# A change to a kernel

A Trainium2 kernel in raw Bass. Each change is traced through the code before it is run; then its result is given, and at the end why.

## The inputs

The reference program's inputs, by name, type and shape:

~~~text
x: float32 [32, 64, 128]
ctx_1024: float32 [32, 1601, 128]
mask_BxS2_bf1: bool [32, 1601]
L0_xattn_self_out_w: float32 [128, 128]
L0_xattn_self_out_b: float32 [128]
L0_xattn_cross_in_w: float32 [384, 128]
L0_xattn_cross_in_b: float32 [384]
L0_xattn_cross_out_w: float32 [128, 128]
L0_xattn_cross_out_b: float32 [128]
L0_xattn_ln1_g: float32 [128]
L0_xattn_ln1_b: float32 [128]
L0_xattn_ln2_g: float32 [128]
L0_xattn_ln2_b: float32 [128]
L0_xattn_ln3_g: float32 [128]
L0_xattn_ln3_b: float32 [128]
L0_xattn_ffn_w1: float32 [512, 128]
L0_xattn_ffn_b1: float32 [512]
L0_xattn_ffn_w2: float32 [128, 512]
L0_xattn_ffn_b2: float32 [128]
L0_attn_Wq: float32 [128, 128]
L0_attn_Wk: float32 [128, 128]
L0_attn_Wv: float32 [128, 128]
L0_attn_Wo: float32 [128, 128]
L0_attn_fmq_w: float32 [16, 16]
L0_attn_fmq_b: float32 [16]
L0_attn_fmk_w: float32 [16, 16]
L0_attn_fmk_b: float32 [16]
L0_attn_rms_w: float32 [16]
L0_ffn_Wr: float32 [128, 8]
L0_ffn_br: float32 [8]
L0_ffn_W1: float32 [8, 128, 192]
L0_ffn_b1: float32 [8, 192]
L0_ffn_W2: float32 [8, 192, 128]
L0_ffn_b2: float32 [8, 128]
L1_xattn_Wq: float32 [1024, 128]
L1_xattn_Wkv: float32 [2048, 128]
L1_xattn_Wout: float32 [128, 1024]
L1_xattn_b_out: float32 [128]
L1_attn_wq: float32 [128, 128]
L1_attn_bq: float32 [128]
L1_attn_wk: float32 [128, 128]
L1_attn_bk: float32 [128]
L1_attn_wv: float32 [128, 128]
L1_attn_bv: float32 [128]
L1_attn_wg: float32 [128, 128]
L1_attn_bg: float32 [128]
L1_attn_wo: float32 [128, 128]
L1_attn_bo: float32 [128]
L1_attn_wd: float32 [16, 128]
L1_attn_bd: float32 [16]
L1_attn_gamma: float32 [128]
L1_attn_beta: float32 [128]
L1_ffn_Wr: float32 [128, 8]
L1_ffn_br: float32 [8]
L1_ffn_W1: float32 [8, 128, 512]
L1_ffn_b1: float32 [8, 512]
L1_ffn_W2: float32 [8, 128, 512]
L1_ffn_b2: float32 [8, 512]
L1_ffn_W3: float32 [8, 512, 128]
L1_ffn_b3: float32 [8, 128]
~~~

## The kernel

This version passes the check below. Parts that the changes do not touch are left out, as marked.

~~~python
from contextlib import ExitStack
import numpy as np
import concourse.bass as bass
from concourse import mybir
P = 128
B, L, D = 32, 64, 128
S = 1601
PAIRS = B // 2
G = 4
GROUPS = PAIRS // G
H = 16
HD = D // H
HP = H // 2
LH = 8
LD = D // LH
XD = 64
HR = 32
HV = HD + 1
# ... lines 19 to 113 left out
def build(nc, A, out, stages=STAGES):
    ctx = ExitStack()
    with ctx:
        c = Shared()
        c.nc, c.A, c.out = nc, A, out
        c.sem = lambda name: ctx.enter_context(nc.semaphore(name))
        sb = lambda name, shape, dt=F32: ctx.enter_context(nc.sbuf_tensor(name, shape, dt))
        c.ps = ctx.enter_context(nc.psum_tensor("banks", [P, 8, 512], F32))
# ... lines 122 to 126 left out
        c.xT = sb("xT", [P, PAIRS + 1, D])
# ... lines 128 to 144 left out
        def C(name, a=0, b=None):
            s, n = C_AT[name]
            return c.c[:, s + a:s + (n if b is None else b)]
        c.W, c.R, c.C = W, R, C
# ... lines 149 to 168 left out
    before = []
    for m in parts:
        m.before, before = before, m.after
# ... lines 172 to 203 left out
    def f32(self, *shape):
        n = int(np.prod(shape))
        v = self.c.arena[:, self.at:self.at + n]
        self.at += n
        assert self.at <= self.c.ARENA, self.at
        if len(shape) > 1:
            names = "abcdef"[:len(shape)]
            v = v.rearrange(f"p ({' '.join(names)}) -> p {' '.join(names)}", **dict(zip(names[1:], shape[1:])))
        return v
# ... lines 213 to 223 left out
def spread(ap, n, axis=2):
    if axis == 2:
        return ap.unsqueeze(2).to_broadcast([P, ap.shape[1], n])
    return ap.unsqueeze(1).to_broadcast([P, n, ap.shape[1]])
def setup(c):
# ... lines 229 to 236 left out
    def pool(eng):
        eng.memset(c.xT[:, PAIRS, :], 0.0).then_inc(constant, 1)
# ... lines 239 to 243 left out
    m.after = [(c.loaded, 64), (constant, 5)]
# ... lines 245 to 249 left out
def wait_if(eng, sem, value):
    if value > 0:
        eng.wait_ge(sem, value)
class Norm:
# ... lines 254 to 264 left out
    def dve(self, eng, g, src, dst, wait=None):
# ... lines 266 to 274 left out
        for j in range(G):
            if j == 0:
                eng.wait_ge(self.s_rstd, g + 1)
            eng.tensor_scalar(dst(j), src(j), self.mv[:, j, 0:1], self.rstd[:, j, :], ALU.subtract,
                              ALU.mult).then_inc(last, 1)
        if self.affine:
            for j in range(G):
                eng.wait_ge(self.s_n, nth(g, j))
                eng.tensor_tensor(dst(j), dst(j), self.c.R(self.affine[0]), ALU.mult).then_inc(self.s_g, 1)
# ... lines 284 to 286 left out
    def act(self, eng, g):
# ... lines 288 to 290 left out
        eng.activation(self.rstd[:, :, 0], self.log, ACT.Exp, scale=-0.5).then_inc(self.s_rstd, 1)
class Norms:
# ... lines 293 to 306 left out
    def pool(self, eng):
        for g in range(GROUPS):
            r = slice(g * G, g * G + G)
            eng.wait_ge(self.s_mv, g * G + G)
            eng.tensor_tensor(self.var[:, r], self.mv[:, r, 1], self.c.eps[:].to_broadcast([P, G]), ALU.add).then_inc(self.s_var, 1)
            eng.wait_ge(self.s_var, g + 1)
            eng.tensor_tensor(self.rstd[:, r], self.var[:, r], self.c.power[:].to_broadcast([P, G]),
                              ALU.pow).then_inc(self.s_rstd, 1)
    def dve_apply(self, eng, g, src, dst):
        eng.wait_ge(self.s_rstd, g + 1)
        for i in range(g * G, g * G + G):
            eng.tensor_scalar(dst(i), src(i), self.mv[:, i, 0:1], self.rstd[:, i:i + 1], ALU.subtract,
                              ALU.mult).then_inc(self.ready, 1)
class Turn:
    def __init__(self, c, name):
        self.c = c
        self.ps, self.ready = c.sem(f"{name}_psum"), c.sem(f"{name}_ready")
    def pe(self, eng, g, src, bank, made):
        for j in range(G):
            eng.wait_ge(made, nth(g, j))
            eng.transpose(bank(j), src(j), self.c.C("ident")).then_inc(self.ps, 1)
    def act(self, eng, g, bank, dst, **kw):
        for j in range(G):
            eng.wait_ge(self.ps, nth(g, j))
            eng.activation(dst(j), bank(j), ACT.Identity if kw else ACT.Copy, **kw).then_inc(self.ready, 1)
class HeadMix:
    def __init__(self, c, k, name):
        self.c = c
        self.spread = k.f32(G, 2, H * L)
        self.pt = k.f32(G, 2 * 512)
        self.vals = k.f32(G, 2 * D)
        n = lambda s: c.sem(f"{name}_{s}")
        self.s_spread, self.s_vps, self.s_vals, self.s_scores = n("keys_spread"), n("values_psum"), n("values"), n("scores")
        self.s_ptps, self.s_pt, self.s_o = n("probs_turned_psum"), n("probs_turned"), n("heads_psum")
    def pool_spread(self, eng, g, keysT, made):
        c = self.c
        for j in range(G):
            eng.wait_ge(made, nth(g, j))
            for b in range(2):
                eng.tensor_tensor(self.spread[:, j, b, :].rearrange("p (h q) -> p h q", h=H),
                                  spread(keysT(j)[:, b * L:(b + 1) * L], H, 1), spread(c.C("head8"), L),
                                  ALU.mult).then_inc(self.s_spread, 1)
    def pe_values(self, eng, g, xT, made, weight):
        c = self.c
        for j in range(G):
            eng.wait_ge(made, nth(g, j))
            for b in range(2):
                for h2 in range(2):
                    mm = eng.matmul(c.ps[h2 * L:(h2 + 1) * L, 2 * j + 1, b * D:(b + 1) * D],
                                    xT(j)[:, b * L:(b + 1) * L], weight, start=True, stop=True)
            mm.then_inc(self.s_vps, 1)
    def dve_values(self, eng, g):
        c = self.c
        for j in range(G):
            eng.wait_ge(self.s_vps, nth(g, j))
            half = c.C("half").unsqueeze(1).unsqueeze(3).to_broadcast([P, 2 * HP, 2, HD])
            v = lambda a: a.rearrange("p (x h d) -> p x h d", h=2, d=HD)
            eng.tensor_tensor(v(self.vals[:, j, :]), v(c.ps[:, 2 * j + 1, 0:2 * D]), half,
                              ALU.mult).then_inc(self.s_vals, 1)
# ... lines 366 to 376 left out
    def pe_turn(self, eng, g, probs, made, scores_read):
        c = self.c
        for j in range(G):
            eng.wait_ge(scores_read, nth(g, j))
            eng.wait_ge(made, nth(g, j))
            for hp in range(HP):
                mm = eng.transpose(c.ps[:, 2 * j + hp // 4, (hp % 4) * P:(hp % 4 + 1) * P],
                                   probs(j)[:, hp * P:(hp + 1) * P], c.C("ident"))
            mm.then_inc(self.s_ptps, 1)
    def act_turn(self, eng, g):
        c = self.c
        for j in range(G):
            eng.wait_ge(self.s_ptps, nth(g, j))
            eng.activation(self.pt[:, j, :].rearrange("p (x n) -> p x n", x=2), c.ps[:, 2 * j:2 * j + 2, :],
                           ACT.Copy).then_inc(self.s_pt, 1)
    def pe_mix(self, eng, g):
        c = self.c
        for j in range(G):
            eng.wait_ge(self.s_pt, nth(g, j))
            for b in range(2):
                for hp in range(HP):
                    mm = eng.matmul(c.ps[b * L:(b + 1) * L, 2 * j, hp * 2 * HD:(hp + 1) * 2 * HD],
                                    self.pt[:, j, hp * P + b * L:hp * P + (b + 1) * L],
                                    self.vals[:, j, b * D + hp * 2 * HD:b * D + (hp + 1) * 2 * HD],
                                    start=True, stop=True)
            mm.then_inc(self.s_o, 1)
def heads(ap, h=H):
    return ap.rearrange("p (h d) -> p h d", h=h)
def self_attention(c):
    m = Stage()
    k = Carver(c)
    N = PAIRS
    scale = D ** -0.5
    xn, on = c.o, c.y
    norms = Norms(c, k, "sa_pre")
    keys = k.f32(N, 2, 4, L)
# ... lines 413 to 424 stand in the diff
    QUAD = (0, 2, 1, 3)
    LAST = N + 6
    def pe(eng):
        def scores(i, y):
            bank = 2 * (i % 2)
            at = slice(y * 4 * L, (y + 1) * 4 * L)
            if y == 0:
# ... lines 432 to 438 stand in the diff
                for x in range(2):
                    h = slice(HR * (2 * y + x), HR * (2 * y + x) + HR)
                    mm = eng.matmul(c.ps[b * L:(b + 1) * L, bank + x, at], c.xT[h, i, b * L:(b + 1) * L],
                                    keys[h, i, b].rearrange("p h q -> p (h q)"), start=True, stop=True)
            mm.then_inc(s["half" if y == 0 else "scores"], 1)
        def turn(i):
            wait_if(eng, s["probs"], i)
            if i == 0:
                eng.wait_ge(s["xT"], GROUPS)
            eng.wait_ge(s["all_exps"], i + 1)
            eng.wait_ge(s["rest_exps"], i + 1)
# ... lines 450 to 456 stand in the diff
            eng.wait_ge(s["probs"], i + 1)
            wait_if(eng, s["heads"], i)
            if i == 0:
                eng.wait_ge(s["values"], 4 * GROUPS)
            for n in range(HP):
                hp = 2 * QUAD[n // 2] + n % 2
                for b in range(2):
                    mm = eng.matmul(c.ps[b * L:(b + 1) * L, 6, hp * 2 * HV:(hp + 1) * 2 * HV],
                                    pt[:, i % 2, n * P + b * L:n * P + (b + 1) * L],
                                    vals[:, i, b, hp].rearrange("p h d -> p (h d)"), start=True, stop=True)
            mm.then_inc(s["mixed"], 1)
        def turn_heads(g):
            eng.wait_ge(s["heads"], 4 * g + 4)
            wait_if(eng, s["yT"], g)
            for j in range(G):
                mm = eng.transpose(c.ps[:, 7, j * P:(j + 1) * P], on[:, g * G + j, :], c.C("ident"))
            mm.then_inc(s["oT_psum"], 1)
        def project(g):
            eng.wait_ge(s["oT"], g + 1)
            eng.matmul(c.ps[:, 7, :], c.C("ident"), grp(xn, g), start=True, stop=False, skip_group_check=True)
            eng.matmul(c.ps[:, 7, :], c.C("ident"), c.R("self_out_b").unsqueeze(1).to_broadcast([P, G, D]), start=False,
                       stop=False, skip_group_check=True)
            for j in range(G):
                mm = eng.matmul(c.ps[:, 7, j * D:(j + 1) * D], oT[:, j * P:(j + 1) * P], c.W("self_out"), start=False,
                                stop=True, skip_group_check=True)
            mm.then_inc(s["proj"], 1)
        def turn_out(g):
            eng.wait_ge(s["normed"], 4 * g + 4)
# ... lines 485 to 528 stand in the diff
            for b in range(2):
                for h2 in range(2):
                    r = slice(h2 * L, (h2 + 1) * L)
                    eng.activation(vals[r, g * G:(g + 1) * G, b, :, h2, 0:HD],
                                   c.ps[r, 6 + b, :].rearrange("p (j n e d) -> p j n e d", j=G, e=2, d=HD)[:, :, :, h2, :],
                                   ACT.Copy).then_inc(s["values"], 1)
        def copy_scores(i):
            bank = 2 * (i % 2)
            view = c.ps[:, bank:bank + 2, :].rearrange("p x (h q) -> p (x h) q", q=L)
            eng.wait_ge(s["sentinels"], 1)
# ... lines 539 to 546 stand in the diff
            eng.activation(heads(rest_e[:, i % 2, :]), rest[:, i % 2, :, 0:L], ACT.Exp, scale=scale)\
               .then_inc(s["rest_exps"], 1)
        def copy(i):
            eng.wait_ge(s["probs_psum"], i + 1)
# ... lines 551 to 579 stand in the diff
        for h2 in range(2):
            r = slice(h2 * L, (h2 + 1) * L)
# ... lines 582 to 587 stand in the diff
            eng.tensor_tensor(var, mv[:, :, 1], c.eps[:].to_broadcast([P, G]), ALU.add).then_inc(s["var"], 1)
            eng.wait_ge(s["var"], g + 1)
            eng.tensor_tensor(rstd, var, c.power[:].to_broadcast([P, G]), ALU.pow).then_inc(s["rstd"], 1)
    def dve(eng):
        norms.dve_stats(eng, lambda i: c.x[:, i, :])
        for g in range(GROUPS):
            norms.dve_apply(eng, g, lambda i: c.x[:, i, :], lambda i: xn[:, i, :])
        eng.memset(sc[:].rearrange("p g h n -> p (g h) n")[:, :, L:L + PAD], BIG).then_inc(s["sentinels"], 1)
        def top(i):
            eng.wait_ge(s["sentinels"], 1)
            eng.wait_ge(s["copied"], i + 1)
            for h in range(H):
                last = eng.max(m8[:, i % 2, h, :], sc[:, i % 2, h, :])
            last.then_inc(s["top8"], 1)
        def mark(i):
# ... lines 603 to 605 left out
            for h in range(H):
                last = eng.match_replace(rest[:, i % 2, h, :], m8[:, i % 2, h, :], sc[:, i % 2, h, :], GONE)
            last.then_inc(s["marked"], 1)
        def divide(i):
            view = c.ps[:, 6, 0:H * HV].rearrange("p (h e) -> p h e", e=HV)
            eng.wait_ge(s["mixed"], i + 1)
            eng.reciprocal(rden[:, i % 2, :], view[:, :, HD]).then_inc(s["recips"], 1)
            eng.wait_ge(s["recips"], i + 1)
            eng.tensor_tensor(heads(on[:, i, :]), view[:, :, 0:HD], spread(rden[:, i % 2, :], HD), ALU.mult)\
               .then_inc(s["heads"], 1)
        def measure(g):
            eng.wait_ge(s["proj"], g + 1)
            for j in range(G):
                eng.bn_stats(stats[:, j, :], c.ps[:, 7, j * D:(j + 1) * D]).then_inc(s["stats"], 1)
            for j in range(G):
                eng.wait_ge(s["stats"], nth(g, j))
                settle(c, eng)
                eng.bn_aggr(mv[:, j, :], stats[:, j, :]).then_inc(s["mean_var"], 1)
        def norm(g):
            eng.wait_ge(s["rstd"], g + 1)
            for j in range(G):
# ... lines 627 to 643 stand in the diff
    return m
def cross_attention_0(c):
    m = Stage()
    scale = HD ** -0.5
    VW = KT * H * HV + HR
    k = Carver(c)
    ctxT = k.f32(2, S)
    kf = k.f32(S)
    kh, kl = k.bf16(S + 1), k.bf16(S + 1)
    k4 = k.bf16(2, 4, S + 1)
    v9 = k.f32(2, VW)
    pr = k.f32(4, 1024)
    qf, qt = k.f32(4, L), k.f32(4, L)
    qhi, qx = k.bf16(4, L), k.bf16(4, L)
# ... lines 658 to 686 left out
    def sp(eng):
# ... lines 688 to 692 left out
        def spread_keys(i, b, sh):
            if sh == 0:
                eng.wait_ge(k_split, i * 8 + 4 * b + 4)
            wait_if(eng, st_ps, i * 28 + 14 * b + 7 * sh - 21)
            eng.wait_ge(k4_preset[b], 1)
            for s in (2 * sh, 2 * sh + 1):
                for t, src in ((0, kh), (1, kl), (2, kh)):
                    for rt in range(2):
                        to, at = L * rt + 2 * HD * t, L * rt + 2 * HD * s
                        eng.dma_start(k4[to:to + 2 * HD, b, s, 0:S], src[at:at + 2 * HD, 0:S])\
                           .then_inc(k4_loaded[b][sh], 16)
        load_ctx(0, 0)
        load_ctx(0, 1)
        spread_keys(0, 0, 0)
        spread_keys(0, 0, 1)
        def body(i, more):
            if more:
                load_ctx(i + 1, 0)
            spread_keys(i, 1, 0)
            spread_keys(i, 1, 1)
            if more:
                load_ctx(i + 1, 1)
                spread_keys(i + 1, 0, 0)
                spread_keys(i + 1, 0, 1)
        pairs(eng, body)
    NDMA = 16 * 12
    def pool(eng):
        def split_keys(i, b):
            for n, (a, z) in enumerate(chunks):
# ... lines 722 to 725 left out
                eng.tensor_tensor(kh[:, a:z], kf[:, a:z], c.one[:].to_broadcast([P, z - a]), ALU.mult).then_inc(k_high, 1)
                eng.wait_ge(k_high, i * 8 + 4 * b + n + 1)
                eng.tensor_tensor(kl[:, a:z], kf[:, a:z], kh[:, a:z], ALU.subtract).then_inc(k_split, 1)
        def split_queries(i, b):
            n = i * 2 + b + 1
            eng.wait_ge(q_made, n)
            eng.tensor_tensor(flat(qhi), flat(qf), c.one[:].to_broadcast([P, 4 * L]), ALU.mult).then_inc(q_high, 1)
            eng.wait_ge(q_high, n)
            eng.tensor_tensor(flat(qt), flat(qhi), c.C("low").to_broadcast([P, 4 * L]), ALU.mult).then_inc(q_low, 1)
# ... lines 735 to 737 left out
            for r2 in range(2):
                eng.tensor_tensor(q4a[:, b, :, r2 * L:(r2 + 1) * L], qx,
                                  c.C("own")[:, r2:r2 + 1].unsqueeze(1).to_broadcast([P, 4, L]), ALU.mult).then_inc(q_spread, 1)
# ... lines 741 to 751 left out
    def pe(eng):
# ... lines 753 to 757 left out
        def keys(i, b, n):
# ... lines 759 to 763 left out
        def values(i, b, n):
            take_bank7((v_made, i * 8 + 4 * b + n + 1))
            for kt in range(4 * n, min(4 * n + 4, KT)):
                w = P if kt < KT - 1 else KL
                mm = eng.matmul(c.ps[0:w, 7, (kt % 4) * P:(kt % 4 + 1) * P], ctxT[:, b, kt * P:kt * P + w],
                                c.W("c_wv"), start=True, stop=True)
            mm.then_inc(v_ps, 1)
        def queries(i, b):
            take_bank7((q_made, i * 2 + b + 1))
            for s in range(4):
                mm = eng.matmul(c.ps[:, 7, s * L:(s + 1) * L], c.W("c_wq", s * P, (s + 1) * P),
                                c.xT[:, i, b * L:(b + 1) * L], start=True, stop=True)
# ... lines 776 to 810 left out
        def scores(i, v, st):
            b, sh = v // 2, v % 2
            at = 7 * v + st
            if st == 0:
                eng.wait_ge(q4b_made, unit_no(i, v) + 1)
            wait_if(eng, p_made, i * 28 + at - 1)
            bank = 2 + 2 * (at % 2)
            for t2 in range(2 if st < STEPS - 1 else 1):
                kt = 2 * st + t2
                w = P if kt < KT - 1 else KL
                for s2 in range(2):
                    for rt in range(2):
                        h = slice(rt * L, rt * L + L)
                        mm = eng.matmul(c.ps[0:w, bank + rt, t2 * 256 + s2 * P:t2 * 256 + (s2 + 1) * P],
                                        k4[h, b, 2 * sh + s2, kt * P:kt * P + w], q4b[h, v % 2, s2, :],
                                        start=True, stop=True)
            mm.then_inc(st_ps, 1)
        def mix(i, v, st):
            b, sh = v // 2, v % 2
            at = 7 * v + st
            eng.wait_ge(p_made, i * 28 + at + 1)
            if st == 0:
                wait_if(eng, o_masked, unit_no(i, v))
                if sh == 0:
                    eng.wait_ge(v_made, i * 8 + 4 * b + 4)
            tiles = [(t2, rt) for t2 in range(2 if st < STEPS - 1 else 1) for rt in range(2)]
            for a, z, first in ((0, 192, 0), (192, 256, 3)):
                for t2, rt in tiles:
                    x = 2 * t2 + rt
                    kt = 2 * st + t2
                    w = P if kt < KT - 1 else KL
                    e = kt * H * HV + (8 * sh + 4 * rt + first) * HV
                    mm = eng.matmul(c.ps[HR * x:HR * x + HR, 6, a:z], v9[0:w, b, e:e + HR],
                               pr[0:w, at % 4, rt * 512 + t2 * 256 + a:rt * 512 + t2 * 256 + z],
                               start=st == 0 and first == 0, stop=kt >= KT - 2, skip_group_check=True)
            if st == STEPS - 1:
                mm.then_inc(o_ps, 1)
        held["until"] = None
        for n in range(4):
            keys(0, 0, n)
        queries(0, 0)
        for n in range(4):
            values(0, 0, n)
        for n in range(4):
            keys(0, 1, n)
# ... lines 856 to 861 left out
        scores(0, 0, 0)
        scores(0, 0, 1)
        def body(i, more):
            for v in range(UNITS):
                b = v // 2
                here = lambda by: more or v + by < UNITS
                for st in range(STEPS):
# ... lines 869 to 873 left out
                    if st < 4:
                        n = st
                        if v % 2 == 0:
                            if here(2):
                                values(*((i, 1) if v == 0 else (i + 1, 0)), n)
# ... lines 879 to 895 left out
    def dve(eng):
# ... lines 897 to 912 left out
        def spread_max(i, v):
# ... lines 914 to 923 left out
            eng.tensor_tensor(o, c.C("shift").rearrange("p (h d) -> p h d", h=2).unsqueeze(1).to_broadcast([P, 4, 2, HD]),
                              mxs.unsqueeze(3).to_broadcast([P, 4, 2, HD]), ALU.mult).then_inc(l_made, 1)
# ... lines 926 to 929 left out
        def mask_mix(i, v):
            n = unit_no(i, v)
            eng.wait_ge(o_ps, n + 1)
            eng.tensor_tensor(om[:].rearrange("p h q -> p (h q)"), c.ps[:, 6, 0:4 * L], c.C("diag"),
                              ALU.mult).then_inc(o_masked, 1)
            eng.wait_ge(o_masked, n + 1)
            eng.tensor_reduce(s1, om[:, 0:3, :].rearrange("p h q -> p q h"), AX, ALU.add).then_inc(s1_made, 1)
        def final(i, v):
# ... lines 938 to 942 left out
            eng.tensor_tensor(c.o[r, i, b * L:(b + 1) * L], c.ps[r, 7, 0:L], rd[r, :], ALU.mult).then_inc(f_out, 1)
        eng.tensor_copy(unit, c.C("ident")).then_inc(unit_made, 1)
# ... lines 945 to 979 left out
    def act(eng):
        def keys(i, b, n):
# ... lines 982 to 985 left out
        def values(i, b, n):
            eng.wait_ge(v_ps, i * 8 + 4 * b + n + 1)
            eng.wait_ge(v_preset, 1)
            kts = min(4, KT - 4 * n)
            w = P if n < 3 else KL
            o = v9[0:w, b, 4 * n * H * HV:(4 * n + kts) * H * HV].rearrange("p (h e) -> p h e", e=HV)[:, :, 0:HD]
            s = c.ps[0:w, 7, 0:kts * P].rearrange("p (h e) -> p h e", e=HD)
            eng.activation(o, s, ACT.Copy).then_inc(v_made, 1)
        def exps(i, v, st):
            at = 7 * v + st
            eng.wait_ge(st_ps, i * 28 + at + 1)
            bank = 2 + 2 * (at % 2)
            w, n = (P, 512) if st < STEPS - 1 else (KL, 256)
            eng.activation(pr[0:w, at % 4, :].rearrange("p (x n) -> p x n", x=2)[:, :, 0:n], c.ps[0:w, bank:bank + 2, 0:n],
                           ACT.Exp, scale=scale).then_inc(p_made, 1)
# ... lines 1001 to 1020 left out
    m.after = [(f_out, PAIRS * UNITS)]
# ... lines 1022 to 1024 left out
def feed_forward(c):
# ... lines 1026 to 1030 left out
    turn = Turn(c, "ff_xT")
# ... lines 1032 to 1035 left out
    def pe(eng):
        for g in range(GROUPS):
            wait_if(eng, s["x_ready"], g * G)
            for j in range(G):
                eng.wait_ge(s["o_copied"], nth(g, j))
                eng.matmul(A_(j), oT[:, j, :], c.W("c_out"), start=True, stop=False)
                eng.matmul(A_(j), c.xT[:, g * G + j, :], c.C("ident"), start=False, stop=True).then_inc(s["proj"], 1)
            turn.pe(eng, g, rows(x2), B_, ln2.ready)
            eng.wait_ge(turn.ready, g * G + G)
# ... lines 1045 to 1083 left out
    m.after = [(s["x_ready"], PAIRS)]
    return m
def linear_attention(c):
    m = Stage()
    k = Carver(c)
    N = PAIRS
    xn, on = c.y, c.o
# ... lines 1091 to 1104 left out
    grp = lambda buf, g: buf[:, g * G:(g + 1) * G, :].rearrange("p i d -> p (i d)")
    by_head = lambda a: a.rearrange("p (h d) -> p h d", d=LD)
    def pe(eng):
        eng.matmul(c.ps[:, 0, 0:D], c.W("l_wq"), c.W("l_fq"), start=True, stop=True)
        eng.matmul(c.ps[:, 0, D:2 * D], c.W("l_wk"), c.W("l_fk"), start=True, stop=True).then_inc(s["fold_psum"], 1)
        for g in range(GROUPS):
# ... lines 1111 to 1114 left out
            mm.then_inc(s["turned"], 1)
        def project(g):
            if g == 0:
                eng.wait_ge(s["folded"], 3)
                eng.wait_ge(s["xT"], GROUPS)
            wait_if(eng, s["q_made"], 4 * g)
            eng.matmul(c.ps[:, 5, :], wq, grp(c.xT, g), start=True, stop=True).then_inc(s["q_psum"], 1)
            wait_if(eng, s["k_made"], 2 * g)
            eng.matmul(c.ps[:, 6, :], wk, grp(c.xT, g), start=True, stop=True).then_inc(s["k_psum"], 1)
# ... lines 1124 to 1127 left out
        def attend(g):
            eng.wait_ge(s["q_made"], 4 * g + 4)
            eng.wait_ge(s["k_made"], 2 * g + 2)
            for half in range(2):
                wait_if(eng, s["attn"], 4 * (g - 1) + 2 * half + 2)
# ... lines 1133 to 1142 left out
        def mix(g):
            eng.wait_ge(s["attn"], 4 * g + 4)
            eng.wait_ge(s["v_made"], g + 1)
            wait_if(eng, s["heads"], g)
            for j in range(G):
                for h in range(LH):
                    for b in range(2):
                        r = slice(b * L, (b + 1) * L)
                        to = j * D + h * LD
                        q = j * 2 * L + h % 2 * L
                        mm = eng.matmul(c.ps[r, 4, to:to + LD], at[r, g % 2, h // 2, q:q + L],
                                        v[r, g * G + j, h * LD:(h + 1) * LD], start=True, stop=True)
            mm.then_inc(s["mix"], 1)
# ... lines 1156 to 1162 left out
        eng.wait_ge(s["heads"], GROUPS)
# ... lines 1164 to 1175 left out
    def act(eng):
        eng.wait_ge(s["fold_psum"], 1)
        eng.activation(wq, c.ps[:, 0, 0:D], ACT.Copy).then_inc(s["folded"], 1)
        eng.activation(wk, c.ps[:, 0, D:2 * D], ACT.Copy).then_inc(s["folded"], 1)
        eng.activation(nbk, c.W("l_bk"), ACT.Copy, scale=-1.0).then_inc(s["folded"], 1)
        for g in range(GROUPS):
            eng.wait_ge(s["turned"], g + 1)
            eng.activation(grp(c.xT, g), c.ps[:, 4 + g, :], ACT.Copy).then_inc(s["xT"], 1)
# ... lines 1184 to 1186 left out
        for g in range(GROUPS):
# ... lines 1188 to 1193 left out
            for f, b in ((0, c.W("l_bk")), (1, nbk)):
                eng.activation(kf[:, g, f, :], c.ps[:, 6, :], ACT.Exp, scale=1.0 - 2.0 * f, bias=b).then_inc(s["k_made"], 1)
        eng.wait_ge(s["sums"], GROUPS)
        eng.activation(lg, ss, ACT.Ln, scale=1.0 / LD, bias=c.eps[:, 0:1]).then_inc(s["logs"], 1)
        eng.wait_ge(s["logs"], 1)
        eng.activation(rr, lg, ACT.Exp, scale=-0.5).then_inc(s["rstd"], 1)
        for g in range(GROUPS):
            eng.wait_ge(s["oT_psum"], g + 1)
            eng.activation(oT[:, g, :], c.ps[:, g, :], ACT.Copy).then_inc(s["oT"], 1)
    def pool(eng):
        norms.pool(eng)
    def dve(eng):
# ... lines 1206 to 1211 left out
        def values(g):
            eng.wait_ge(s["v_psum"], g + 1)
            eng.tensor_copy(grp(v, g), c.ps[:, 7, :]).then_inc(s["v_made"], 1)
        def masked(g):
            for r in range(4):
                eng.wait_ge(s["attn_psum"], 2 * g + r // 2 + 1)
                wait_if(eng, s["mix"], g - 1)
                eng.tensor_tensor(at[:, g % 2, r, :].rearrange("p (x q) -> p x q", q=L),
                                  c.ps[:, r, :].rearrange("p (x q) -> p x q", q=L), spread(c.C("causal"), 2 * G, 1),
                                  ALU.mult).then_inc(s["attn"], 1)
        def squares(g):
            eng.wait_ge(s["mix"], g + 1)
            eng.tensor_copy(grp(on, g), c.ps[:, 4, :]).then_inc(s["heads"], 1)
            eng.wait_ge(s["heads"], g + 1)
            wait_if(eng, s["sums"], g)
            eng.tensor_tensor(sq, grp(on, g), grp(on, g), ALU.mult).then_inc(s["squares"], 1)
# ... lines 1228 to 1236 left out
        for g in range(GROUPS):
# ... lines 1238 to 1242 left out
            eng.tensor_tensor(o, o, c.R("rms").unsqueeze(1).to_broadcast([P, G, D]), ALU.mult).then_inc(s["weighted"], 1)
        for g in range(GROUPS):
            eng.wait_ge(s["out_psum"], g + 1)
            eng.tensor_tensor(grp(c.x, g), c.ps[:, 4 + g, :], grp(c.x, g), ALU.add).then_inc(s["x_ready"], 1)
    m.engines = dict(pe=pe, dve=dve, act=act, pool=pool)
    m.after = [(s["x_ready"], GROUPS)]
    return m
def mixture(c, layer):
# ... lines 1251 to 1253 left out
    N = PAIRS
# ... lines 1255 to 1263 left out
    xn = k.f32(N, D)
# ... lines 1265 to 1278 left out
    xT = lambda g: c.xT[:, g * G:(g + 1) * G, :].rearrange("p i d -> p (i d)")
# ... lines 1280 to 1284 left out
    def pe(eng):
# ... lines 1286 to 1291 left out
        for g in range(GROUPS):
            eng.wait_ge(s["xT"], g + 1)
# ... lines 1294 to 1298 left out
        def hidden(g, u):
# ... lines 1300 to 1302 left out
            if layer == 1:
                eng.matmul(c.ps[:, n % 2, :], w1[:, w], xT(g), start=True, stop=True).then_inc(s["hidden_psum"], 1)
            else:
                bk = 2 * (n % 2)
                eng.matmul(c.ps[:, bk, :], w1[:, w], xT(g), start=True, stop=True)
                eng.matmul(c.ps[:, bk + 1, :], w2[:, w], xT(g), start=True, stop=True).then_inc(s["hidden_psum"], 1)
# ... lines 1309 to 1317 left out
        def biases(g):
            if g == 0:
                eng.wait_ge(s["comb"], 1)
                eng.transpose(c.ps[:, 7, 0:P], comb.rearrange("p i e -> p (i e)"), c.C("ident")).then_inc(s["combT_psum"], 1)
# ... lines 1322 to 1339 left out
    def act(eng):
        for g in range(GROUPS):
            eng.wait_ge(s["turned_psum"], g + 1)
            eng.activation(xT(g), c.ps[:, g, :], ACT.Copy).then_inc(s["xT"], 1)
        eng.wait_ge(s["shifted"], 1)
        eng.activation(ex.rearrange("p i e -> p (i e)"), lg.rearrange("p i e -> p (i e)"), ACT.Exp).then_inc(s["exps"], 1)
        def weights():
            eng.wait_ge(s["combT_psum"], 1)
            eng.activation(combT, c.ps[:, 7, 0:P], ACT.Copy).then_inc(s["combT"], 1)
# ... lines 1349 to 1360 left out
    def pool(eng):
        eng.wait_ge(s["mean_var"], N)
        eng.tensor_tensor(var, mv[:, :, 1], c.eps[:].to_broadcast([P, N]), ALU.add).then_inc(s["var"], 1)
        eng.wait_ge(s["var"], 1)
        eng.tensor_tensor(rstd, var, c.power[:].to_broadcast([P, N]), ALU.pow).then_inc(s["rstd"], 1)
    def dve(eng):
        eng.memset(pr[:, :, E:E + NS], BIG).then_inc(s["sentinels"], 1)
# ... lines 1368 to 1374 left out
        for i in range(N):
            eng.tensor_scalar(xn[:, i, :], c.x[:, i, :], mv[:, i, 0:1], rstd[:, i:i + 1], ALU.subtract,
                              ALU.mult).then_inc(s["normed"], 1)
        eng.wait_ge(s["logits"], 1)
        eng.tensor_tensor(lg, c.ps[:, 6, 0:N * E].rearrange("p (i e) -> p i e", e=E),
                          c.R(row).unsqueeze(1).to_broadcast([P, N, E]), ALU.add).then_inc(s["biased"], 1)
# ... lines 1381 to 1386 left out
        eng.wait_ge(s["exps"], 1)
        if layer == 1:
# ... lines 1389 to 1392 left out
            eng.tensor_tensor(pr[:, :, 0:E], ex, spread(sm, E), ALU.mult).then_inc(s["probs"], 1)
        eng.wait_ge(s["sentinels"], 1)
# ... lines 1395 to 1405 left out
        if layer == 1:
            eng.scalar_tensor_tensor(out=comb, in0=rest[:, :, 0:E], scalar=GONE / 2, in1=pr[:, :, 0:E], op0=ALU.is_le,
                                     op1=ALU.mult).then_inc(s["comb"], 1)
        else:
            eng.scalar_tensor_tensor(out=ex, in0=rest[:, :, 0:E], scalar=GONE / 2, in1=ex, op0=ALU.is_le,
                                     op1=ALU.mult).then_inc(s["chosen"], 1)
# ... lines 1412 to 1416 left out
            eng.tensor_tensor(comb, ex, spread(sm, E), ALU.mult).then_inc(s["comb"], 1)
# ... lines 1418 to 1435 left out
        for g in range(GROUPS):
            for e in range(E):
                if layer == 2:
                    for f in range(FT):
# ... lines 1440 to 1444 left out
                        eng.scalar_tensor_tensor(out=hT[:, n % NH, :], in0=c.ps[:, 2 * (n % 2) + 1, :],
                                                 scalar=c.W("m2_b2", n % units, n % units + 1), in1=gate[:, n % 2, :],
                                                 op0=ALU.add, op1=ALU.mult).then_inc(s["hidden"], 1)
# ... lines 1448 to 1452 left out
    m.after = [(s["out_added"], GROUPS * E), (s["bias_added"], GROUPS)]
# ... lines 1454 to 1456 left out
def queries_1(c):
# ... lines 1458 to 1460 left out
    xn = k.f32(G, D)
    pre, turn = Norm(c, k, "q1_pre"), Turn(c, "q1_xT")
# ... lines 1463 to 1481 left out
    def act(eng):
        for a, dst in ((0, c.fold), (1, c.foldv)):
            for q in range(4):
                eng.wait_ge(s["fold_psum"], 4 * a + q + 1)
                eng.activation(dst[:, 4 * q:4 * q + 4, :].rearrange("p (x h) d -> p h x d", h=2),
                               c.ps[:, 2 * q:2 * q + 2, 0:2 * D].rearrange("p h (x d) -> p h x d", x=2),
                               ACT.Copy).then_inc(s["folded"], 1)
# ... lines 1489 to 1491 left out
    def dve(eng):
        for g in range(GROUPS):
            pre.dve(eng, g, lambda j: c.x[:, g * G + j, :], rows(xn), wait=lambda j: wait_if(eng, turn.ready, g * G))
    m.engines = dict(sp=sp, pe=pe, dve=dve, act=act)
    m.after = [(turn.ready, PAIRS), (s["folded"], 8)]
    return m
def cross_attention_1(c):
    m = Stage()
    scale = XD ** -0.5
# ... lines 1501 to 1532 left out
    preset, unit_made, mask_turned, hidden = sem("preset"), sem("unit_made"), sem("mask_turned"), sem("mask_ready")
    ctx_high, ctx_split = sem("ctx_high"), sem("ctx_split")
    q_ps, q_high, q_low = sem("q_psum"), sem("q_high"), sem("q_low")
    scored, copied, peaks = sem("scores_psum"), sem("scores_copied"), sem("running_max")
    p_ps, mx_made, mx_high, mx_low, m_ps = (sem(f"max_{n}") for n in ("turned", "made", "high", "low", "spread"))
    shifted, exps, sums = sem("shifted"), sem("probs"), sem("probs_summed")
# ... lines 1539 to 1549 left out
    def sp(eng):
        eng.dma_start(rows8[0:B, 0:S], c.A["mask"]).then_inc(mask_loaded, 16)
        n = (KT - 1) * P
        eng.wait_ge(preset, 3)
# ... lines 1554 to 1561 left out
    def pool(eng):
        eng.memset(ctxn[:, :, (KT - 1) * P:KT * P], 0.0).then_inc(preset, 1)
        eng.memset(ch[:, :, S:SP], 0.0).then_inc(preset, 1)
        eng.memset(cl[:, :, S:SP], 0.0).then_inc(preset, 1)
        def split(bt, n):
# ... lines 1567 to 1570 left out
            eng.tensor_tensor(ch[:, b, a:z], ctxT[:, a:z], c.one[:].to_broadcast([P, z - a]), ALU.mult).then_inc(ctx_high, 1)
            eng.wait_ge(ctx_high, SPLIT * bt + n + 1)
            eng.tensor_tensor(cl[:, b, a:z], ctxT[:, a:z], ch[:, b, a:z], ALU.subtract).then_inc(ctx_split, 1)
        def add(v, j):
            a, z = tile_pairs[j][1:]
            tiles = st[:, v % 2, a:z, :]
            eng.wait_ge(exps, v * NP + j + 1)
# ... lines 1578 to 1598 left out
    def pe(eng):
# ... lines 1600 to 1604 left out
        def scores(n):
            v, kt = n // KT, n % KT
            bt, b, half = v // 2, v // 2 % 2, v % 2
            if kt == 0:
                eng.wait_ge(q_low, bt // 2 * 4 + 2 * half + 2)
                eng.wait_ge(ctx_split, SPLIT * bt + SPLIT)
            wait_if(eng, copied, n - SB + 1)
            q = slice(half * QU, half * QU + QU)
            w = slice(kt * P, kt * P + P)
            o = c.ps[:, n % SB, 0:QU]
            i = bt // 2 % 2
            eng.matmul(o, ch[:, b, w], qh[:, i, b, q], start=True, stop=False)
            eng.matmul(o, ch[:, b, w], ql[:, i, b, q], start=False, stop=False)
            eng.matmul(o, cl[:, b, w], qh[:, i, b, q], start=False, stop=True).then_inc(scored, 1)
# ... lines 1619 to 1632 left out
        def mix(n):
            v, kt = n // KT, n % KT
            b = v // 2 % 2
            if kt == 0:
                eng.wait_ge(ctx_loaded[b], (v // 4 + 1) * 32)
                wait_if(eng, u_made, v - 1)
            eng.wait_ge(exps, v * NP + kt // 2 + 1)
            eng.matmul(c.ps[:, R_MIX + v % 2, :], ctxn[:, b, kt * D:(kt + 1) * D], st[:, v % 2, kt, :],
                       start=kt == 0, stop=kt == KT - 1).then_inc(mixed, 1)
# ... lines 1642 to 1705 left out
    def dve(eng):
        def running_max(n):
# ... lines 1708 to 1710 left out
            eng.wait_ge(copied, n + 1)
# ... lines 1712 to 1736 left out
        def project(v):
# ... lines 1738 to 1740 left out
            for t in range(TU):
# ... lines 1742 to 1748 left out
                eng.scalar_tensor_tensor(out=acc[:, b, :], in0=c.ps[:, R_SMALL, t * P:t * P + D], scalar=rden[:, v % 2, t:t + 1],
                                         in1=before, op0=ALU.mult, op1=ALU.add).then_inc(y_added, 1)
# ... lines 1751 to 1764 left out
        eng.tensor_scalar(rows[0:B, 0:S], rows[0:B, 0:S], -1.0, -NOTHING, ALU.add, ALU.mult).then_inc(hidden, 1)
        eng.wait_ge(hidden, 3)
        eng.tensor_scalar(first_acc, c.R("x_b"), c.C("half")[:, 0:1], None, ALU.mult).then_inc(bias_ready, 1)
        eng.tensor_copy(unit, c.C("ident")).then_inc(unit_made, 1)
# ... lines 1769 to 1797 left out
    def act(eng):
        def copy(n):
            v, kt = n // KT, n % KT
            eng.wait_ge(scored, n + 1)
            wait_if(eng, mixed, n - 2 * KT + 1)
            if v >= 2:
                eng.wait_ge(sums, (v - 2) * NP + max(kt // 2, 1))
            eng.activation(st[:, v % 2, kt, :], c.ps[:, n % SB, :], ACT.Identity, bias=hide[:, kt, v // 2:v // 2 + 1])\
               .then_inc(copied, 1)
# ... lines 1807 to 1840 left out
    m.after = [(out_made, B)]
    return m
def rotary_attention(c):
    m = Stage()
    k = Carver(c)
    N = PAIRS
    xn, qT, gate, on = c.fold, c.foldv, c.y, c.o
# ... lines 1848 to 1850 left out
    keys = k.f32(N, 2, 4, L)
# ... lines 1852 to 1854 left out
    dd, sc, pt = k.f32(2, H * L), k.f32(2, H * L), k.f32(2, 2 * 512)
# ... lines 1856 to 1864 left out
    grp = lambda buf, g: buf[:, g * G:(g + 1) * G, :].rearrange("p i d -> p (i d)")
    by_head = lambda a: a.rearrange("p (h d) -> p h d", d=HD)
    four = lambda row: row.unsqueeze(1).to_broadcast([P, G, D])
    LAST = N + 11
# ... lines 1869 to 1873 left out
    def pe(eng):
# ... lines 1875 to 1892 left out
        def values(g):
            wait_if(eng, s["values"], 4 * g)
            for j in range(G):
                for b in range(2):
                    at = (j % 2) * 2 * D + b * D
                    for h2 in range(2):
                        mm = eng.matmul(c.ps[h2 * L:(h2 + 1) * L, 6 + j // 2, at:at + D],
                                        c.xT[:, g * G + j, b * L:(b + 1) * L], c.W("a_wv"), start=True, stop=True)
            mm.then_inc(s["values_psum"], 1)
# ... lines 1902 to 1923 left out
        def scores(i, y):
            bank = 2 * (i % 2)
# ... lines 1926 to 1946 left out
        def turn(i):
            eng.wait_ge(s["exps"], i + 1)
            eng.wait_ge(s["probs"], i)
            if i == 0:
                eng.wait_ge(s["decay_e"], 1)
            for hp in range(HP):
                mm = eng.transpose(c.ps[:, 4 + hp // 4, (hp % 4) * P:(hp % 4 + 1) * P], sc[:, i % 2, hp * P:(hp + 1) * P],
                                   c.C("ident"))
            mm.then_inc(s["probs_psum"], 1)
        def mix(i):
            eng.wait_ge(s["probs"], i + 1)
            wait_if(eng, s["heads"], i)
            if i == 0:
                eng.wait_ge(s["values"], 4 * GROUPS)
            for n in range(HP):
                hp = 2 * QUAD[n // 2] + n % 2
                for b in range(2):
                    mm = eng.matmul(c.ps[b * L:(b + 1) * L, 6, hp * 2 * HV:(hp + 1) * 2 * HV],
                                    pt[:, i % 2, n * P + b * L:n * P + (b + 1) * L],
                                    vals[:, i, b, hp].rearrange("p h d -> p (h d)"), start=True, stop=True)
            mm.then_inc(s["mixed"], 1)
# ... lines 1968 to 2014 left out
    def act(eng):
# ... lines 2016 to 2019 left out
        def spread_keys(g):
            eng.wait_ge(s["rotated"], g + 1)
            for h in range(4):
                eng.activation(keys[:, g * G:(g + 1) * G, :, h, :].rearrange("p i b q -> p (i b) q"),
                               kT[:, g % 2, :].rearrange("p (x q) -> p x q", q=L), ACT.Copy,
                               scale=c.C("head4")[:, h:h + 1]).then_inc(s["keys"], 1)
        def evict_values(g):
            eng.wait_ge(s["preset"], 3)
            eng.wait_ge(s["values_psum"], g + 1)
            for x in range(2):
                at = g * G + 2 * x
                for h2 in range(2):
                    r = slice(h2 * L, (h2 + 1) * L)
                    eng.activation(vals[r, at:at + 2, :, :, h2, 0:HD].rearrange("p i b h d -> p (i b h) d"),
                                   c.ps[r, 6 + x, :].rearrange("p (n e d) -> p n e d", e=2, d=HD)[:, :, h2, :],
                                   ACT.Copy).then_inc(s["values"], 1)
# ... lines 2036 to 2048 left out
        eng.activation(flat, flat, ACT.Identity, bias=c.one[:, 0:1]).then_inc(s["decay_e1"], 1)
# ... lines 2050 to 2052 left out
        eng.activation(flat, flat, ACT.Exp, scale=-8.0 * LN2, bias=c.dec[:, 0:1]).then_inc(s["decay_x"], 1)
        eng.wait_ge(s["decay_x"], 1)
        eng.activation(flat, flat, ACT.Ln, scale=-1.0, bias=c.one[:, 0:1]).then_inc(s["decay"], 1)
# ... lines 2056 to 2058 left out
        def exps(i):
            eng.wait_ge(s["shifted"], i + 1)
            eng.activation(sc[:, i % 2, :], sc[:, i % 2, :], ACT.Exp).then_inc(s["exps"], 1)
        def copy(i):
            eng.wait_ge(s["probs_psum"], i + 1)
            wait_if(eng, s["mixed"], i - 1)
            eng.activation(pt[:, i % 2, :].rearrange("p (x n) -> p x n", x=2), c.ps[:, 4:6, :], ACT.Copy)\
               .then_inc(s["probs"], 1)
# ... lines 2067 to 2098 left out
    def dve(eng):
# ... lines 2100 to 2122 left out
        def shift(i):
            bank = 2 * (i % 2)
            view = c.ps[:, bank:bank + 2, :].rearrange("p x (h q) -> p (x h) q", q=L)
# ... lines 2126 to 2130 left out
        def divide(i):
            view = c.ps[:, 6, 0:H * HV].rearrange("p (h e) -> p h e", e=HV)
            eng.wait_ge(s["mixed"], i + 1)
            eng.reciprocal(rden[:, i % 2, :], view[:, :, HD]).then_inc(s["recips"], 1)
            eng.wait_ge(s["recips"], i + 1)
            eng.tensor_tensor(heads(on[:, i, :]), view[:, :, 0:HD], spread(rden[:, i % 2, :], HD), ALU.mult)\
               .then_inc(s["heads"], 1)
# ... lines 2138 to 2153 left out
        def scale(g):
# ... lines 2155 to 2183 left out
    m.after = [(s["x_ready"], GROUPS)]
# ... lines 2185 to 2270 left out
~~~

## The check

Each version is built for the chip and then run in the instruction-level simulator with its race detector on. The run must end, and the outputs must be finite and agree with the reference within bounds. A version can fail by a data race, a semaphore race, a deadlock, NaN or inf, wrong values, a read of memory that it has not written, or a refusal by the build. The simulator fills memory that was never written with NaN and refuses most reads of bytes that still belong to an earlier tile.

## Change 1, to the kernel above

~~~diff
--- before.py
+++ after.py
@@ -413,12 +413,12 @@
     vals = k.f32(N, 2, HP, 2, HV)
     sc, rest = k.f32(2, H, L + PAD), k.f32(2, H, L + PAD)
     m8 = k.f32(2, H, 8)
-    all_e, rest_e, pt = k.f32(2, H * L), k.f32(2, H * L), k.f32(2, 2 * 512)
+    all_e, rest_e, pt = k.f32(3, H * L), k.f32(2, H * L), k.f32(2, 2 * 512)
     rden = k.f32(2, H)
     oT = k.f32(G * D)
     stats, mv, var, rstd = k.f32(G, 6), k.f32(G, 2), k.f32(G), k.f32(G)
     s = {n: c.sem(f"sa_{n}") for n in (
-        "preset", "sentinels", "turned", "xT", "keys", "values_psum", "values", "half", "scores", "copied", "all_exps",
+        "preset", "sentinels", "turned", "xT", "keys", "first_keys", "values_psum", "values", "half", "scores", "copied", "all_exps",
         "top8", "marked", "rest_exps", "probs_psum", "probs", "mixed", "recips", "heads", "oT_psum", "oT", "proj", "stats",
         "mean_var", "var", "rstd", "normed", "yT_psum", "yT")}
     grp = lambda buf, g: buf[:, g * G:(g + 1) * G, :].rearrange("p i d -> p (i d)")
@@ -432,7 +432,10 @@
                 wait_if(eng, s["copied"], i - 1)
                 wait_if(eng, s["all_exps"], i - 1)
                 eng.wait_ge(s["xT"], i // G + 1)
-                eng.wait_ge(s["keys"], 4 * (i // G) + 4)
+                if i < G:
+                    eng.wait_ge(s["first_keys"], 4)
+                else:
+                    eng.wait_ge(s["keys"], 4 * (i // G))
             else:
                 eng.wait_ge(s["half"], i + 1)
             for b in range(2):
@@ -450,7 +453,7 @@
             for n in range(HP):
                 o = c.ps[:, 4 + n // 4, (n % 4) * P:(n % 4 + 1) * P]
                 r = slice(n * P, (n + 1) * P)
-                eng.matmul(o, all_e[:, i % 2, r], c.C("ident"), start=True, stop=False)
+                eng.matmul(o, all_e[:, i % 3, r], c.C("ident"), start=True, stop=False)
                 mm = eng.matmul(o, rest_e[:, i % 2, r], c.C("minus"), start=False, stop=True)
             mm.then_inc(s["probs_psum"], 1)
         def mix(i):
@@ -485,44 +488,57 @@
             for j in range(G):
                 mm = eng.transpose(c.ps[:, 7, j * P:(j + 1) * P], on[:, g * G + j, :], c.C("ident"))
             mm.then_inc(s["yT_psum"], 1)
-        for g in range(GROUPS):
-            bank = 4 + g % 2
+        def turn_in(g):
             wait_if(eng, s["xT"], g - 1)
             for j in range(G):
                 i = g * G + j
                 eng.wait_ge(norms.ready, i + 1)
-                mm = eng.transpose(c.ps[:, bank, j * P:(j + 1) * P], xn[:, i, :], c.C("ident"))
+                mm = eng.transpose(c.ps[:, 4 + g % 2, j * P:(j + 1) * P], xn[:, i, :], c.C("ident"))
             mm.then_inc(s["turned"], 1)
+        def values(g):
             wait_if(eng, s["values"], 4 * g)
             for b in range(2):
                 mm = eng.matmul(c.ps[:, 6 + b, :], c.C("twice", b * P, (b + 1) * P), grp(xn, g), start=True, stop=True)
             mm.then_inc(s["values_psum"], 1)
-            if g == 0:
-                scores(0, 0)
-                scores(0, 1)
-        for t in range(LAST):
+        turn_in(0)
+        turn_in(1)
+        scores(0, 0)
+        values(0)
+        scores(0, 1)
+        scores(1, 0)
+        turn_in(2)
+        scores(1, 1)
+        values(1)
+        turn_in(3)
+        values(2)
+        for t in range(1, LAST):
             if t + 1 < N:
                 scores(t + 1, 0)
-            if 1 <= t <= N:
-                mix(t - 1)
+            if 2 <= t < N + 2:
+                mix(t - 2)
             if t + 1 < N:
                 scores(t + 1, 1)
-            if t < N:
-                turn(t)
+            if t <= N:
+                turn(t - 1)
+            if t == 1:
+                values(3)
             for g in range(GROUPS):
-                if t == 4 * g + 5:
+                if t == 4 * g + 6:
                     turn_heads(g)
-                if t == 4 * g + 6:
+                if t == 4 * g + 7:
                     project(g)
-                if t == 4 * g + 8:
+                if t == 4 * g + 9:
                     turn_out(g)
     def act(eng):
-        def spread_keys(g):
-            eng.wait_ge(s["xT"], g + 1)
+        def first_keys():
+            eng.wait_ge(s["xT"], 1)
             for h in range(4):
-                eng.activation(keys[:, g * G:(g + 1) * G, :, h, :].rearrange("p i b q -> p (i b) q"),
-                               grp(c.xT, g).rearrange("p (x q) -> p x q", q=L), ACT.Copy,
-                               scale=c.C("head4")[:, h:h + 1]).then_inc(s["keys"], 1)
+                eng.activation(keys[:, 0:G, :, h, :].rearrange("p i b q -> p (i b) q"),
+                               grp(c.xT, 0).rearrange("p (x q) -> p x q", q=L), ACT.Copy,
+                               scale=c.C("head4")[:, h:h + 1]).then_inc(s["first_keys"], 1)
+        def copy_turned(g):
+            eng.wait_ge(s["turned"], g + 1)
+            eng.activation(grp(c.xT, g), c.ps[:, 4 + g % 2, :], ACT.Copy).then_inc(s["xT"], 1)
         def evict_values(g):
             eng.wait_ge(s["preset"], 3)
             eng.wait_ge(s["values_psum"], g + 1)
@@ -539,8 +555,8 @@
             eng.wait_ge(s["scores"], i + 1)
             wait_if(eng, s["marked"], i - 1)
             eng.activation(sc[:, i % 2, :, 0:L], view, ACT.Copy).then_inc(s["copied"], 1)
-            wait_if(eng, s["probs_psum"], i - 1)
-            eng.activation(heads(all_e[:, i % 2, :]), view, ACT.Exp, scale=scale).then_inc(s["all_exps"], 1)
+            wait_if(eng, s["probs_psum"], i - 2)
+            eng.activation(heads(all_e[:, i % 3, :]), view, ACT.Exp, scale=scale).then_inc(s["all_exps"], 1)
         def exps(i):
             eng.wait_ge(s["marked"], i + 1)
             wait_if(eng, s["probs_psum"], i - 1)
@@ -551,29 +567,33 @@
             wait_if(eng, s["mixed"], i - 1)
             eng.activation(pt[:, i % 2, :].rearrange("p (x n) -> p x n", x=2), c.ps[:, 4:6, :], ACT.Copy)\
                .then_inc(s["probs"], 1)
-        for g in range(GROUPS):
-            eng.wait_ge(s["turned"], g + 1)
-            eng.activation(grp(c.xT, g), c.ps[:, 4 + g % 2, :], ACT.Copy).then_inc(s["xT"], 1)
-            spread_keys(g)
-            if g == 0:
-                copy_scores(0)
-            evict_values(g)
-        for t in range(LAST + 1):
-            if 1 <= t <= N:
-                copy(t - 1)
+        copy_turned(0)
+        first_keys()
+        copy_turned(1)
+        copy_scores(0)
+        evict_values(0)
+        copy_scores(1)
+        copy_turned(2)
+        evict_values(1)
+        copy_turned(3)
+        for t in range(1, LAST + 1):
+            if t <= N:
+                exps(t - 1)
             if t + 1 < N:
                 copy_scores(t + 1)
+            if t <= 2:
+                evict_values(t + 1)
             for g in range(GROUPS):
-                if t == 4 * g + 6:
+                if t == 4 * g + 7:
                     eng.wait_ge(s["oT_psum"], g + 1)
                     wait_if(eng, s["proj"], g)
                     eng.activation(oT, c.ps[:, 7, :], ACT.Copy).then_inc(s["oT"], 1)
-                if t == 4 * g + 9:
+                if t == 4 * g + 10:
                     eng.wait_ge(s["yT_psum"], g + 1)
                     eng.activation(grp(c.xT, g), c.ps[:, 7, :], ACT.Identity, scale=c.W("ln1_gc"), bias=c.W("ln1_bc"))\
                        .then_inc(s["yT"], 1)
-            if t < N:
-                exps(t)
+            if t <= N:
+                copy(t - 1)
     def pool(eng):
         eng.memset(vals.rearrange("p i b h e d -> p (i b h e d)"), 0.0).then_inc(s["preset"], 1)
         eng.wait_ge(s["preset"], 1)
@@ -582,6 +602,13 @@
             eng.memset(vals[r, :, :, :, h2, HD:HV].rearrange("p i b h d -> p (i b h) d"), 1.0).then_inc(s["preset"], 1)
         eng.wait_ge(s["preset"], 3)
         norms.pool(eng)
+        for g in range(1, GROUPS):
+            eng.wait_ge(s["xT"], g + 1)
+            for h in range(4):
+                eng.tensor_tensor(keys[:, g * G:(g + 1) * G, :, h, :].rearrange("p i b q -> p (i b) q"),
+                                  grp(c.xT, g).rearrange("p (x q) -> p x q", q=L),
+                                  c.C("head4")[:, h:h + 1].unsqueeze(2).to_broadcast([P, 2 * G, L]), ALU.mult)\
+                   .then_inc(s["keys"], 1)
         for g in range(GROUPS):
             eng.wait_ge(s["mean_var"], 4 * g + 4)
             wait_if(eng, s["normed"], 4 * g)
@@ -627,17 +654,17 @@
                 eng.tensor_scalar(on[:, g * G + j, :], c.ps[:, 7, j * D:(j + 1) * D], mv[:, j, 0:1], rstd[:, j:j + 1],
                                   ALU.subtract, ALU.mult).then_inc(s["normed"], 1)
         for t in range(LAST):
+            if 3 <= t < N + 3:
+                divide(t - 3)
             if t < N:
                 top(t)
-            if 2 <= t < N + 2:
-                divide(t - 2)
             for g in range(GROUPS):
-                if t == 4 * g + 8:
+                if t == 4 * g + 9:
                     norm(g)
             if t < N:
                 mark(t)
             for g in range(GROUPS):
-                if t == 4 * g + 7:
+                if t == 4 * g + 8:
                     measure(g)
     m.engines = dict(pe=pe, dve=dve, act=act, pool=pool)
     m.after = [(s["yT"], GROUPS)]
~~~

### Trace

1. Hunks in order.
- `all_e` goes from 2 to 3 slots (+1024 f32, 4 KiB per partition). Semaphore `first_keys` is added.
- `scores(i, 0)`: for i<4 waits `first_keys` 4, otherwise `keys` 4*(i//4).
- `turn`: reads `all_e[:, i % 3]`.
- PE order: the group loop is split into `turn_in` (banks 4,5) and `values` (banks 6,7). A hand-written prologue precedes a loop from t=1, with `mix(t-2)`, `turn(t-1)`, `values(3)` at t=1, and the group steps one trip later.
- ACT: `spread_keys` becomes `first_keys` for group 0, and the group loop's copy into `c.xT` becomes `copy_turned`. `copy_scores` uses slot i%3 and waits `probs_psum` i-2. There is a new prologue, then a loop with `exps(t-1)`, `copy_scores(t+1)`, `evict_values(t+1)` for t<=2, and `copy(t-1)` last.
- Pool: builds `keys` for groups 1..3.
- DVE: `divide(t-3)` comes before `top`; `norm` and `measure` move one trip later.

2. `all_e` slots. `copy_scores(i)` writes slot i%3, whose last reader is `turn(i-3)`. That turn is the (i-2)th to increment `probs_psum`, and the write waits `wait_if(eng, s["probs_psum"], i - 2)`. For i=3 the wait is 1, which means `turn(0)` is done. The ring is covered. `rest_e` keeps 2 slots with wait i-1, so for i=2 it waits 1, `turn(0)` again. Covered.

3. Keys. The first read for i=0..3 waits `first_keys` 4, which is four ACT increments. For i=4 the wait is `keys` 4; pool's g=1 trip gives 4, g=2 gives 8 and g=3 gives 12. For i=12 the wait is 12. Pool waits `xT` g+1 before reading `grp(c.xT, g)`. The operands are SBUF only: `keys`, `c.xT` and a constant column broadcast to [P, 8, 64]. GpSimd may not touch PSUM, and none is named. The key count is sound, and ACT and pool write disjoint groups.

4. PSUM banks in the prologue. `turn_in(2)` rewrites bank 4 after `xT` 1, and `turn_in(3)` rewrites bank 5 after `xT` 2, each following the ACT copy of that bank. `values(1)` waits `values` 4, `values(2)` waits 8 and `values(3)` waits 12; each `evict_values` gives 4 (b times h2). `turn(0)` overwrites banks 4 and 5 after `xT` 4. `scores(2, 0)` reuses bank 0 after `copied` 1 and `all_exps` 1. No unordered access is found here.

5. Does the prologue run to its end on both queues? PE: `turn_in(0)`, `turn_in(1)`, then `scores(0,0)` needs `xT` 1 and `first_keys` 4, which ACT supplies first. `values(0)` and `scores(0,1)` follow, and `scores(1,0)` needs nothing new. `turn_in(2)` and `scores(1,1)` follow. `values(1)` needs ACT's `evict_values(0)`, which comes after `copy_scores(0)` (needs `scores` 1, already issued). `turn_in(3)` follows, then `values(2)` needs `evict_values(1)`; ACT reaches it after `copy_scores(1)` (`scores` 2) and `copy_turned(2)` (`turned` 3). All of these are met. ACT ends with `copy_turned(3)`, giving `xT` 4. Totals: `values` 8, `copied` 2, `scores` 2.

6. Trip t=1. PE: `scores(2,0)`, `scores(2,1)` bring `scores` to 3; no mix, since 2 <= t is false. `turn(0)` waits `rest_exps` 1. ACT: `exps(0)` needs `marked` 1; DVE's `top(0)` and `mark(0)` follow `copied` 1 (mark's own waits are left out). Then `copy_scores(2)` sees `scores` 3, and `evict_values(2)` needs `values_psum` 3, from the prologue. `values` becomes 12. `copy(0)` waits `probs_psum` 1 from `turn(0)`, giving `probs` 1. PE's `values(3)` waits `values` 12, met, and `values_psum` becomes 4. This trip completes.

7. Trip t=2. PE issues, in order: `scores(3, 0)`, `mix(0)`, `scores(3, 1)`, `turn(1)`. `scores(3,0)` needs `copied` 2 and `all_exps` 2, both there. `mix(0)` has `i == 0`, so `eng.wait_ge(s["values"], 4 * GROUPS)` asks for 16, while `values` stands at 12. The remaining 4 come from `evict_values(3)`.

8. Where is `evict_values(3)` on ACT? In trip t=2, by `if t <= 2: evict_values(t + 1)`, placed after `copy_scores(t + 1)`, here `copy_scores(3)`. That call starts with `eng.wait_ge(s["scores"], i + 1)`, so 4. `scores` stands at 3; the fourth increment is the `y == 1` half, `scores(3, 1)`, since the first half goes to `half`. On PE `scores(3, 1)` sits behind `mix(0)`.

9. Is there a way out? `exps(1)` ahead of `copy_scores(3)` needs `marked` 2, which DVE supplies from `copied` 2, so ACT does get to `copy_scores(3)`. PE's wait is held in its own instruction stream: the Trainium skill says each engine has its own stream and synchronizes with the others only through semaphores, and the ScalarE queue is strict FIFO, so `evict_values(3)` cannot pass `copy_scores(3)`. On TensorE only LDWEIGHTS is pulled ahead; matmuls stay in program order, so `scores(3, 1)` cannot pass `mix(0)`. Other writers of `values` or `scores`: only `evict_values` and `scores(.,1)` in the shown lines. The cycle is closed: `mix(0)` → `values` 16 → `evict_values(3)` → `copy_scores(3)` → `scores` 4 → `scores(3,1)` → `mix(0)`.

10. Remaining places. In the old order all four `evict_values` calls preceded the t loop, so the 16 was safe; here the last one moved past a score wait. DVE's `divide(0)` at t=3 is never served. The later shifts of `turn_heads`, `project`, `turn_out` to 4g+6, 4g+7, 4g+9 match ACT's 4g+7 and 4g+10 and DVE's 4g+8 and 4g+9, but are not reached. The arena limit is in lines left out, so the 4 KiB growth cannot be totalled.

11. Forecast: the wait cycle at t=2 holds on every schedule, as it depends only on program order and counts. No race or unwritten read was found ahead of it. A space refusal remains only a remote possibility. The run is expected to stop with PE at `mix(0)` and ACT at `copy_scores(3)`.

Verdict before the run: it deadlocks (chance of passing: 3 in 100).

### Result

The version deadlocked.

~~~text
DeadlockException: Deadlock detected!
simulate(): machine quiescent with 44 timeline(s) still parked — deadlock:
  core 0 I-1156: parked on SemWait { wait: SyncWait { sync_type: semaphore, id: 115, ant_name: Some("sa_values"), wait_mode: sem_ge_imm, wait_value: Some(16), wait_reg: None }, receive_overhead_ns: 29 }
  core 0 I-14494: parked on SemWait { wait: SyncWait { sync_type: semaphore, id: 125, ant_name: Some("sa_mixed"), wait_mode: sem_ge_imm, wait_value: Some(1), wait_reg: None }, receive_overhead_ns: 7 }
[cut]
~~~

## Trying a fix

Step 9's cycle is the fault: the printed `sa_values` wait for 16, on I-1156, is `mix(0)`, and the `sa_mixed` wait for 1, on I-14494, fits `divide(0)`; the other waits are cut. A repair must place `evict_values(3)` ahead of ACT's `copy_scores(3)`, with all 16 increments still awaited.

~~~diff
--- before.py
+++ after.py
@@ -580,8 +580,8 @@
             if t <= N:
                 exps(t - 1)
+            if t <= 2:
+                evict_values(t + 1)
             if t + 1 < N:
                 copy_scores(t + 1)
-            if t <= 2:
-                evict_values(t + 1)
             for g in range(GROUPS):
                 if t == 4 * g + 7:
~~~

At t=1 `evict_values(2)` needs `values_psum` 3 from PE's prologue. At t=2 `evict_values(3)` needs `values_psum` 4, issued by `values(3)` behind `turn(0)`, which `exps(0)` feeds. Neither needs a later score, so `values` reaches 16 before `mix(0)` blocks anything. Space and counts stay the same. The later trips, never reached before, are the risk: the shifted group steps match by count and end within `LAST`, but a race there or in left-out lines could still show. Chance of passing: 88 in 100.

The patched version passed the check.

The pass confirms that with `evict_values(t + 1)` ahead of `copy_scores(t + 1)` both queues run to their end, and that the later trips, never reached before, hold in the simulator; the patched version was not run on a chip. The patch cures the cycle and keeps the wait for 16 and the rest of the change. It gives up only the place of two `evict_values` calls behind a score copy. The sentence that a repair must move `evict_values(3)` was too strict: `scores(3, 1)` ahead of `mix(0)` on PE would open the same cycle (not run).

## Why change 1 failed

The rule: a count awaited in full must be reachable without anything that the waiting queue issues later. It comes from the code's counts plus the Trainium skill's statement that each engine has its own instruction stream and meets the others only through semaphores.

Before the change, every `evict_values` preceded the t loop, and of the score copies only `copy_scores(0)` stood ahead of any of them. A chip with these streams would hang too (not run).

The trace in hindsight. Steps 7 to 9 decided it, and their counts hold on a recount. Step 8 is wrong in one detail: `copy_scores` starts with the wait for `sentinels` 1, and the wait for `scores` comes after it. DVE's `memset` ahead of its t loop meets that first wait, so the cycle is unchanged. Step 10 foresaw that `divide(0)` would never be served. The arena size, left open there because of left-out lines, is settled: the program was built and simulated, so 4 KiB more fits. Step 6 relied on `mark`, whose waits are left out; the patched version's pass shows that they do not block the loop.

To carry over. When a producer moves into a software-pipelined loop, compare each one-time full-count wait such as `values` 16 with the trip of the last increment, and check what stands ahead of that increment on its own queue.
